# A change to a kernel

A Trainium2 kernel in Tile. Each change is traced through the code before it is run; then its result is given, and at the end why.

## The inputs

The reference program's inputs, by name, type and shape:

~~~text
x: float32 [2, 1024, 256]
ctx_1024: float32 [2, 154, 256]
mask_BxS2_bf1: bool [2, 154]
mask_Bx1xSxS2_if1: int32 [2, 1, 1024, 154]
L0_attn_W_DKV: float32 [256, 64]
L0_attn_W_UK: float32 [64, 256]
L0_attn_W_UV: float32 [64, 256]
L0_attn_W_UQ: float32 [256, 256]
L0_attn_W_O: float32 [256, 256]
L0_xattn_gm: float32 [256]
L0_xattn_bm: float32 [256]
L0_xattn_gl: float32 [256]
L0_xattn_bl: float32 [256]
L0_xattn_Wq: float32 [256, 1024]
L0_xattn_Wk: float32 [256, 1024]
L0_xattn_Wv: float32 [256, 1024]
L0_xattn_Wo: float32 [1024, 256]
L0_ffn_router_w: float32 [256, 8]
L0_ffn_router_b: float32 [8]
L0_ffn_expert_w: float32 [8, 256, 256]
L0_ffn_expert_b: float32 [8, 256]
L1_attn_Wqkv: float32 [768, 256]
L1_attn_bqkv: float32 [768]
L1_attn_Wproj: float32 [256, 256]
L1_attn_bproj: float32 [256]
L1_xattn_Wq: float32 [256, 256]
L1_xattn_bq: float32 [256]
L1_xattn_Wk: float32 [256, 256]
L1_xattn_bk: float32 [256]
L1_xattn_Wv: float32 [256, 256]
L1_xattn_bv: float32 [256]
L1_xattn_Wo: float32 [256, 256]
L1_xattn_bo: float32 [256]
L1_ffn_w_gate: int32 [768, 256]
L1_ffn_w_up: int32 [768, 256]
L1_ffn_w_down: int32 [256, 768]
L2_attn_in_proj_w: float32 [256, 1024]
L2_attn_conv_w: float32 [512, 4]
L2_attn_conv_b: float32 [512]
L2_attn_x_proj_w: float32 [512, 48]
L2_attn_dt_proj_w: float32 [16, 512]
L2_attn_dt_proj_b: float32 [512]
L2_attn_A_log: float32 [512, 16]
L2_attn_D: float32 [512]
L2_attn_out_proj_w: float32 [512, 256]
L2_attn_ln_g: float32 [256]
L2_attn_ln_b: float32 [256]
L2_attn_ff_w1: float32 [256, 1024]
L2_attn_ff_b1: float32 [1024]
L2_attn_ff_w2: float32 [1024, 256]
L2_attn_ff_b2: float32 [256]
L2_xattn_w_sim: float32 [768]
L2_xattn_b_sim: float32 [1]
L2_xattn_W_qv: float32 [1024, 256]
L2_xattn_b_qv: float32 [256]
L2_ffn_ln1_w: float32 [256]
L2_ffn_ln2_w: float32 [256]
L2_ffn_wq: float32 [256, 256]
L2_ffn_wk: float32 [256, 256]
L2_ffn_wv: float32 [256, 256]
L2_ffn_wo: float32 [256, 256]
L2_ffn_gate_w: float32 [8, 256]
L2_ffn_w1: float32 [8, 512, 256]
L2_ffn_w2: float32 [8, 256, 512]
L2_ffn_w3: float32 [8, 512, 256]
L3_attn_W_DQ: float32 [128, 16]
L3_attn_W_UQ: float32 [16, 128]
L3_attn_W_DKV: float32 [256, 16]
L3_attn_W_UKV: float32 [32, 256]
L3_attn_W_QR: float32 [64, 16]
L3_attn_W_KR: float32 [64, 16]
L3_attn_W_O: float32 [16, 16]
L3_attn_q_norm_w: float32 [16]
L3_attn_k_norm_w: float32 [16]
L3_xattn_Wq: float32 [256, 256]
L3_xattn_Wk: float32 [256, 256]
L3_xattn_Wv: float32 [256, 256]
L3_xattn_Wo: float32 [256, 256]
L3_xattn_bo: float32 [256]
L3_ffn_wq: float32 [256, 256]
L3_ffn_bq: float32 [256]
L3_ffn_wk: float32 [256, 256]
L3_ffn_bk: float32 [256]
L3_ffn_wv: float32 [256, 256]
L3_ffn_bv: float32 [256]
L3_ffn_wo: float32 [256, 256]
L3_ffn_bo: float32 [256]
L3_ffn_ln1_g: float32 [256]
L3_ffn_ln1_b: float32 [256]
L3_ffn_ln2_g: float32 [256]
L3_ffn_ln2_b: float32 [256]
L3_ffn_wr: float32 [256, 8]
L3_ffn_w1: float32 [8, 256, 1024]
L3_ffn_b1: float32 [8, 1024]
L3_ffn_w2: float32 [8, 1024, 256]
L3_ffn_b2: float32 [8, 256]
~~~

## The kernel

This version passes the check below. Parts that the changes do not touch are left out, as marked.

~~~python
from contextlib import ExitStack
import numpy as np
import concourse.bass as bass
import concourse.tile as tile
from concourse import bass_isa, mybir
F32 = mybir.dt.float32
I32 = mybir.dt.int32
U8 = mybir.dt.uint8
AF = mybir.ActivationFunctionType
ALU = mybir.AluOpType
AX = mybir.AxisListType
PSUM = bass.MemoryType.PSUM
P = 128
D = 256
B = 2
S = 1024
T = B * S
NT = T // P
BT = S // P
SC = 154
H = 16
DH = 16
E = 8
SLOT = 4608
WBUFS = 2
NEG = -1e30
# ... lines 27 to 48 left out
        at, where = 0, {}
# ... lines 50 to 102 left out
def _constants():
# ... lines 104 to 116 left out
    at, where = 0, {}
    for k, a in parts.items():
        where[k] = (at, at + a.shape[1])
        at += a.shape[1]
    return np.concatenate(list(parts.values()), axis=1).astype(np.float32), where
def _arrays(inputs):
    f = {k: np.asarray(v) for k, v in inputs.items()}
    arrays, where = {}, {}
# ... lines 125 to 134 left out
class Model:
    def __init__(self, ctx, tc, ap, where, order):
        self.tc, self.nc, self.ap, self.where, self.order = tc, tc.nc, ap, where, order
# ... lines 138 to 141 left out
        self.small = pool("small", 4)
        self.blocks = {}
# ... lines 144 to 148 left out
        w = where["const"]
        n = max(hi for _, hi in w.values())
        const = keep.tile([P, n], F32, name="const")
        nc.scalar.dma_start(out=const, in_=ap["const"])
        self.c = {k: const[:, lo:hi] for k, (lo, hi) in w.items()}
        self.ident = self.c["ident"]
        self.ctxT = keep.tile([P, B, 2, SC], F32, name="ctxT")
        nc.scalar.dma_start(out=self.ctxT.rearrange("p b k s -> p (b k s)"), in_=ap["ctxT"])
    def fetch(self, name):
        n = self.ap[name].shape[1]
        t = self.wpool.tile([P, SLOT], self.ap[name].dtype, name=f"w_{name}", tag="w")
        self.nc.sync.dma_start(out=t[:, :n], in_=self.ap[name])
        self.blocks[name] = t
    def weights(self, name, ahead=WBUFS):
        assert self.order[0] == name, (self.order, name)
        for other in self.order[:ahead]:
            if other not in self.blocks:
                self.fetch(other)
# ... lines 167 to 172 stand in the diff
            if scale is None:
                self.nc.scalar.copy(out, in_)
            else:
                self.nc.scalar.activation(out, in_, AF.Copy, scale=scale)
        elif scale is None:
            self.nc.vector.tensor_copy(out, in_)
        else:
            self.nc.vector.tensor_scalar(out, in_, scale, None, ALU.mult)
    def mm(self, out, pairs):
        for i, (lhsT, rhs) in enumerate(pairs):
            self.nc.tensor.matmul(out, lhsT, rhs, start=i == 0, stop=i == len(pairs) - 1)
    def norm(self, pool, src, dst, n, eps, rms=False, parts=P):
        nc = self.nc
        stats = pool.tile([P, n, 6], F32, name="stats")
        mv = pool.tile([P, n, 2], F32, name="mv")
        r = pool.tile([P, n], F32, name="rstd")
        e = pool.tile([P, 1], F32, name="eps")
        nc.vector.memset(e, eps)
        for t in range(n):
            nc.vector.bn_stats(stats[:parts, t, :], src[:parts, t, :])
            nc.vector.bn_aggr(mv[:parts, t, :], stats[:parts, t, :])
        var = mv[:parts, :, 1]
        if rms:
            sq = pool.tile([P, n], F32, name="sq")
            nc.vector.tensor_tensor(sq[:parts], mv[:parts, :, 0], mv[:parts, :, 0], ALU.mult)
            nc.vector.tensor_tensor(sq[:parts], sq[:parts], var, ALU.add)
            var = sq[:parts]
# ... lines 200 to 208 left out
    def transposed(self, psum, src, dst, n, tag="tp", g=None, b=None):
        nc = self.nc
        for c in range(2):
            for t0 in range(0, n, 4):
                m = min(4, n - t0)
                pt = psum.tile([P, 4, P], F32, name="tp", tag=tag)
                for t in range(m):
                    nc.tensor.transpose(pt[:, t, :], src[:, t0 + t, c * P : c * P + P], self.ident)
                o = dst[:, c, t0 * P : (t0 + m) * P]
# ... lines 218 to 220 left out
                elif g is not None:
                    nc.vector.tensor_scalar(o, i, g[:, c : c + 1], None, ALU.mult)
                else:
                    self.evac(o, i)
    def normed(self, pool, psum, eps=1e-5, g=None, b=None, rms=False, src=None, twice=False, t0=0, n=NT):
        xT = pool.tile([P, 2, n * P], F32, name="xT")
        with self.tc.tile_pool(name="xn", bufs=1) as xp:
            xn = xp.tile([P, n, D], F32, name="xn")
            self.norm(xp, (self.x if src is None else src)[:, t0 : t0 + n, :], xn, n, eps, rms)
            if twice:
                self.norm(xp, xn, xn, n, eps, rms)
            self.transposed(psum, xn, xT, n, g=g, b=b)
# ... lines 233 to 240 stand in the diff
        return cx
    def project_parts(self, pt_pool, sb, o, w, x, t, tag="pt"):
        nc = self.nc
        k = o.shape[1] // P
        held = {}
        def turned():
            pt = pt_pool.tile([P, 4, P], F32, name="onT", tag=tag)
            for c in range(k):
                nc.tensor.transpose(pt[:, c, :], o[:, c * P : c * P + P], self.ident)
            held["onT"] = onT = sb.tile([P, 4, P], F32, name="onT", bufs=2)
            self.evac(onT[:, :k, :], pt[:, :k, :])
        def projected():
            onT = held["onT"]
            po = pt_pool.tile([P, 4, P], F32, name="po", tag=tag).rearrange("p t q -> p (t q)")[:, :D]
            self.mm(po, [(onT[:, c, :], w[:, c * D : c * D + D]) for c in range(k)])
            nc.vector.tensor_tensor(x[:, t, :], x[:, t, :], po, ALU.add)
        return [turned, projected]
    def project_out(self, pt_pool, sb, o, w, x, t, tag="pt"):
        for part in self.project_parts(pt_pool, sb, o, w, x, t, tag):
            part()
    def normalised(self, pt_pool, sb, oT, h, d, tag="pt"):
        nc = self.nc
        pt = pt_pool.tile([P, h, 32], F32, name="otok", tag=tag)
        for ch in range(4):
            nc.tensor.transpose(pt[:, 4 * ch : 4 * ch + 4, :].rearrange("p h d -> p (h d)"), oT[:, ch, :], self.ident)
        rec = self.small.tile([P, h], F32, name="rec")
        nc.vector.reciprocal(rec, pt[:, :, d])
        on = sb.tile([P, h, d], F32, name="on", bufs=2)
        nc.vector.tensor_tensor(on, pt[:, :, :d], rec.unsqueeze(2).to_broadcast([P, h, d]), ALU.mult)
        return on.rearrange("p h d -> p (h d)")
    def finish(self, pt_pool, sb, oT, h, d, wo, x, t, tag="pt"):
        onf = self.normalised(pt_pool, sb, oT, h, d, tag)
        if wo is None:
            self.nc.vector.tensor_tensor(x[:, t, :], x[:, t, :], onf, ALU.add)
        else:
            self.project_out(pt_pool, sb, onf, wo, x, t, tag)
    def attention(self, b, qT, kT, v, causal, wo, x):
        nc, tc = self.nc, self.tc
        QB = 512
        QT = QB // P
        with ExitStack() as c:
# ... lines 282 to 284 left out
            po_pool = pool("att_o", 1, space=PSUM)
            steps = [(qb, ch) for qb in range(S // QB) for ch in range(4)]
            M = []
# ... lines 288 to 293 left out
            def score(s, lhs, rhs, j, ch, l0, l1, r0, r1):
                r = slice(32 * j, 32 * j + 32)
                nc.tensor.matmul(s, lhs[r, ch, l0:l1], rhs[r, ch, r0:r1], start=True, stop=True)
            def a_items(i):
                qb, ch = steps[i]
                out = []
                for t in range(QT):
                    qt = qb * QT + t
# ... lines 302 to 309 left out
            def a_matmul(item, j):
                i, t, half, k0, k1, hp, halves = item
                qb, ch = steps[i]
                if i not in mms:
                    mms[i] = self.small.tile([P, QT, 2, 4], F32, name="mm", bufs=3)
# ... lines 315 to 322 left out
            def m_columns(i):
                qb, ch = steps[i]
                mm, m = mms.pop(i), M[i % 2]
# ... lines 326 to 343 left out
                    pTs[i, kc] = sb.tile([P, 4, QB], F32, name="pT", bufs=6)
                h = 2 * hp + j
                s = pb.tile([P, QB], F32, name="sb", tag="sb")
# ... lines 347 to 352 left out
            def values(i, kcs):
                qb, ch = steps[i]
                last = nk(qb) - 1
                if kcs[0] == 0:
                    os[i] = po_pool.tile([P, QB], F32, name="o")
                for kc in kcs:
                    p = pTs.pop((i, kc))
                    n = (qb + 1) * QB - max(qb * QB, kc * P) if causal else QB
                    for j in range(4):
                        nc.tensor.matmul(os[i][32 * j : 32 * j + 32, QB - n :], v[:, kc, 4 * ch + j, :], p[:, j, :n],
                                         start=kc == 0, stop=kc == last)
                if kcs[-1] == last:
                    if ch == 0:
                        oTs[qb] = sb.tile([P, 4, QB], F32, name="oT")
                    nc.scalar.copy(oTs[qb][:, ch, :], os.pop(i))
            def finish(qb, t):
                oT = oTs[qb][:, :, t * P : t * P + P]
                at = b * BT + qb * QT + t
                held = []
                def first():
                    onf = self.normalised(pb, sb, oT, H, DH, tag="sb")
                    if wo is None:
                        nc.vector.tensor_tensor(x[:, at, :], x[:, at, :], onf, ALU.add)
                    else:
                        held.extend(self.project_parts(pb, sb, onf, wo, x, at, tag="sb"))
                return [first] + ([] if wo is None else [lambda: held[0](), lambda: held[1]()])
            LEAD, LAG, KB, FIN, STEP, GAP = 4, 3, 2, 3, 1, 2
# ... lines 380 to 402 left out
            with tc.manual_schedule():
                first = len(a_items(0)) + LEAD
# ... lines 405 to 410 left out
                for i, (qb, ch) in enumerate(steps):
                    B = b_items(i)
# ... lines 413 to 439 left out
    def heads_T(self, psum, dst, w, xT, c0, n, scale=None, bias=None, kparts=P):
        nc = self.nc
        for ch in range(w[0].shape[1] // P):
            for t0 in range(0, n, 512):
                t1 = min(n, t0 + 512)
                ps = psum.tile([P, 512], F32, name="hT", tag="tp")
                self.mm(ps[:, : t1 - t0], [(wk[:kparts, ch * P : ch * P + P], xk[:kparts, c0 + t0 : c0 + t1]) for wk, xk in zip(w, xT)])
                o = dst[:, ch, t0:t1]
                if bias is None:
                    self.evac(o, ps[:, : t1 - t0], scale)
                else:
                    nc.vector.tensor_scalar(o, ps[:, : t1 - t0], bias[:, ch : ch + 1], scale or 1.0, ALU.add, ALU.mult)
    def attend(self, name, make, wq, wk, wv, wo, x, causal=False, bq=None, bk=None, bv=None):
        nc, tc = self.nc, self.tc
        for b in range(B):
            with ExitStack() as c:
                sb = c.enter_context(tc.tile_pool(name=f"{name}{b}", bufs=1))
                qT = sb.tile([P, 4, S], F32, name="qT")
                kT = sb.tile([P, 4, S], F32, name="kT")
# ... lines 459 to 461 left out
                with tc.tile_pool(name=f"{name}{b}p", bufs=3, space=PSUM) as psum, tc.tile_pool(name=f"{name}{b}x", bufs=1) as xp:
# ... lines 463 to 466 left out
                    for t in range(BT):
                        pv = psum.tile([P, D], F32, name="pv", tag="tp")
                        self.mm(pv, [(xk[:, t * P : t * P + P], w[:kparts]) for xk, w in zip(kv, wv)])
                        pvh = pv.rearrange("p (h d) -> p h d", h=H)
                        if bv is None:
                            self.evac(v[:, t, :, :DH], pvh)
                        else:
                            nc.vector.tensor_tensor(v[:, t, :, :DH], pvh, bv.rearrange("p (h d) -> p h d", h=H), ALU.add)
                self.attention(b, qT, kT, v, causal, wo, x)
    def of_normed(self, **kw):
        def make(b, pool, psum):
            xT = self.normed(pool, psum, t0=b * BT, n=BT, **kw)
            chunks = [xT[:, k, :] for k in range(2)]
            return chunks, chunks
        return make
    def L0_attn(self):
        w = self.weights("b0")
        def make(b, pool, psum):
            xT = self.normed(pool, psum, t0=b * BT, n=BT)
            ckv = pool.tile([64, S], F32, name="ckv")
            for t0 in range(0, S, 512):
                ps = psum.tile([64, 512], F32, name="c", tag="tp")
                self.mm(ps, [(w["dkv"][:, k * 64 : k * 64 + 64], xT[:, k, t0 : t0 + 512]) for k in range(2)])
                self.evac(ckv[:, t0 : t0 + 512], ps)
            return [xT[:, k, :] for k in range(2)], [ckv]
# ... lines 492 to 664 stand in the diff
        first = sb.tile([P, NT], F32, name="first")
        nc.vector.tensor_reduce(mx, v, AX.X, ALU.max)
        nc.vector.tensor_tensor(hot, v, bc(mx), ALU.is_equal)
        nc.vector.tensor_tensor(hot, hot, self.c["desc"].unsqueeze(1).to_broadcast([P, NT, E]), ALU.mult)
        nc.vector.tensor_reduce(first, hot, AX.X, ALU.max)
        nc.vector.tensor_tensor(hot, hot, bc(first), ALU.is_equal)
    def softmax8(self, sb, v, out):
        nc = self.nc
        bc = lambda a: a.unsqueeze(2).to_broadcast([P, NT, E])
        r = sb.tile([P, NT], F32, name="smr")
        nc.vector.tensor_reduce(r, v, AX.X, ALU.max)
        nc.vector.tensor_tensor(out, v, bc(r), ALU.subtract)
        nc.scalar.activation(out, out, AF.Exp)
        nc.vector.tensor_reduce(r, out, AX.X, ALU.add)
        nc.vector.reciprocal(r, r)
        nc.vector.tensor_tensor(out, out, bc(r), ALU.mult)
    def logits(self, psum, sb, xT, w):
        pl = psum.tile([P, NT, E], F32, name="logits", tag="tp")
        for t in range(NT):
            self.mm(pl[:, t, :], [(xT[:, k, t * P : t * P + P], w[:, k * E : k * E + E]) for k in range(2)])
# ... lines 685 to 687 left out
    def queues(self, psum, sb, hot):
        nc = self.nc
        N = 2 * NT
# ... lines 691 to 693 left out
        pt = psum.tile([P, N, E], F32, name="ptot", tag="tp")
        nc.tensor.matmul(pt.rearrange("p n e -> p (n e)"), self.c["ones"], flat, start=True, stop=True)
        tot, sums = sb.tile([P, N, E], F32, name="tot"), [sb.tile([P, N, E], F32, name=f"sum{i}") for i in range(2)]
        nc.vector.tensor_copy(tot, pt)
        src, step, i = tot, 1, 0
        while step < N:
            dst = sums[i]
            nc.vector.tensor_tensor(dst[:, step:, :], src[:, step:, :], src[:, : N - step, :], ALU.add)
            nc.vector.tensor_copy(dst[:, :step, :], src[:, :step, :])
            src, step, i = dst, 2 * step, 1 - i
# ... lines 704 to 707 left out
    def sitting(self, psum, sb, rows, cols):
        nc = self.nc
        ps = psum.tile([P, cols], F32, name="sit", tag="tp")
        for i, row in enumerate(rows):
# ... lines 712 to 718 left out
            at = sb.tile([P, NT, P], F32, name="at_p")
# ... lines 720 to 735 left out
        for t0 in range(0, NT, 4):
# ... lines 737 to 744 left out
    def L0_ffn(self):
        nc, tc = self.nc, self.tc
        w = self.weights("b2")
        with tc.tile_pool(name="l0f", bufs=1) as sb, tc.tile_pool(name="l0f_p", bufs=4, space=PSUM) as psum:
# ... lines 749 to 760 left out
                    po = psum.tile([P, 512], F32, name="po", tag="tp")
# ... lines 762 to 767 left out
        with tc.tile_pool(name="l1a", bufs=1) as sb, tc.tile_pool(name="l1a_p", bufs=4, space=PSUM) as psum:
            xT = self.normed(sb, psum)
            qkv = sb.tile([P, B, BT, 3 * D], F32, name="qkv")
# ... lines 771 to 774 left out
                        ps = psum.tile([P, 512], F32, name="qkv", tag="tp")[:, : c1 - c0]
# ... lines 776 to 805 left out
        tail = SC - P
# ... lines 807 to 809 left out
            qT = sb.tile([P, 2, T], F32, name="qT")
# ... lines 811 to 831 left out
                        pv = psum.tile([P, D], F32, name="pv", tag="tp")
# ... lines 833 to 875 left out
                pT = sb.tile([P, 2, 4, P], F32, name="pT", bufs=3)
                for k, n in enumerate((P, tail)):
                    pt = pt_pool.tile([P, 4, P], F32, name="pt", tag="pt")
# ... lines 879 to 891 left out
                    held["oT", t] = oT = sb.tile([P, 4, P], F32, name="oT", bufs=2)
                    self.evac(oT, o)
            def finish(t):
                self.finish(pt_pool, sb, held.pop(("oT", t)), H, DH, w["o"], self.x, t)
# ... lines 896 to 913 left out
    def ffn(self, psum, sb, xT, w1, w2, x, w3=None, b1=None, act=AF.Silu, gate=None):
# ... lines 915 to 935 left out
                po = psum.tile([P, D], F32, name="po", tag="pt")
# ... lines 937 to 941 left out
        for t0 in range(0, T + 512, 512):
# ... lines 943 to 948 left out
        with tc.tile_pool(name="l1f", bufs=1) as sb, tc.tile_pool(name="l1f_p", bufs=4, space=PSUM) as psum:
# ... lines 950 to 957 left out
    def L2_ffn(self):
# ... lines 959 to 961 left out
        with tc.tile_pool(name="l2f", bufs=1) as sb:
            h = sb.tile([P, NT, D], F32, name="h0")
            with tc.tile_pool(name="l2f_n", bufs=1) as np_:
# ... lines 965 to 967 left out
    def L2_experts(self, w, h):
# ... lines 969 to 971 left out
        with ExitStack() as c:
# ... lines 973 to 986 left out
            with tc.tile_pool(name="l2e_r", bufs=1) as rp, tc.tile_pool(name="l2e_q", bufs=4, space=PSUM) as psum:
# ... lines 988 to 990 left out
                    xn = rp.tile([P, 4, D], F32, name="xn", bufs=2)
                    self.norm(rp, h[:, t0 : t0 + 4, :], xn, 4, 1e-5, rms=True)
                    nc.sync.dma_start(out=xs.rearrange("(n p) d -> p n d", p=P)[:, t0 : t0 + 4, :], in_=xn)
                    xT = rp.tile([P, 2, 4 * P], F32, name="xT", bufs=2)
# ... lines 995 to 1020 left out
                row = rp.tile([P, 2 * NT], F32, name="row")
# ... lines 1022 to 1070 left out
            def turn_h(j):
                ha = held.pop(("h", j))
                pt = psum.tile([P, 4, P], F32, name="hT", tag="tr")
                for k in range(4):
                    nc.tensor.transpose(pt[:, k, :], ha[:, k * P : k * P + P], self.ident)
                hT = fp.tile([P, 4, P], F32, name="hT", bufs=2)
                nc.scalar.copy(hT, pt)
                held["hT", j] = hT
            def down_part(j):
                hT, e = held.pop(("hT", j)), held.pop(("e", j))
                po = psum.tile([P, D], F32, name="po")
# ... lines 1082 to 1102 left out
                for i in range(2):
                    yg = fp.tile([P, D], F32, name="yg", bufs=8)
                    self.gathered(yg, yd, out_of[:, i * NT + t : i * NT + t + 1])
                    x = self.x[:, t, :]
                    nc.vector.scalar_tensor_tensor(x, yg, gates[i][:, t : t + 1], x, ALU.mult, ALU.add)
    def L2_xattn(self):
        nc, tc = self.nc, self.tc
        w = self.weights("b8")
        tail = SC - P
        ws = w["ws"]
        wq = [w["w"][:, k * D : k * D + D] for k in range(8)]
        with ExitStack() as c:
# ... lines 1115 to 1121 stand in the diff
            self.transposed(psum, xn, xT, NT)
            rhs = sb.tile([P, B, 2, SC], F32, name="rhs")
            row = sb.tile([P, B, SC], F32, name="row")
            w2 = sb.tile([P, 2, P], F32, name="w2")
            for k in range(2):
                nc.vector.tensor_scalar(w2[:, k, :], self.c["ones"], ws[:, 2 + k : 3 + k], None, ALU.mult)
            for b in range(B):
                for k in range(2):
                    nc.vector.tensor_scalar(rhs[:, b, k, :], self.ctxT[:, b, k, :], ws[:, 4 + k : 5 + k], ws[:, k : k + 1], ALU.mult, ALU.add)
                pr = psum.tile([P, SC], F32, name="row", tag="tp")
                self.mm(pr, [(w2[:, k, :], self.ctxT[:, b, k, :]) for k in range(2)])
                nc.vector.tensor_scalar(row[:, b, :], pr, w["bs"], None, ALU.add)
            mx = sb.tile([P, NT], F32, name="mx")
            hqT = sb.tile([P, 2, T], F32, name="hqT")
            for t0 in range(0, NT, 4):
                b = t0 // BT
                s = sb.tile([P, 4, SC], F32, name="s", bufs=2)
                for t in range(4):
                    psx = psum.tile([P, SC], F32, name="sim", tag="tp")
                    self.mm(psx, [(xT[:, k, (t0 + t) * P : (t0 + t + 1) * P], rhs[:, b, k, :]) for k in range(2)])
                    nc.vector.tensor_tensor(s[:, t, :], psx, row[:, b, :], ALU.add)
                bc = lambda a: a.unsqueeze(2).to_broadcast([P, 4, SC])
                nc.vector.tensor_reduce(mx[:, t0 : t0 + 4], s, AX.X, ALU.max)
                nc.vector.tensor_tensor(s, s, bc(mx[:, t0 : t0 + 4]), ALU.subtract)
                nc.scalar.activation(s, s, AF.Exp)
                den = self.small.tile([P, 4], F32, name="den4")
# ... lines 1148 to 1150 left out
                pT = sb.tile([P, 2, 4 * P], F32, name="pT", bufs=2)
                for k, n in enumerate((P, tail)):
                    pt = psum.tile([P, 4, P], F32, name="pt", tag="tp")
# ... lines 1154 to 1160 left out
            top = sb.tile([P, B], F32, name="top")
# ... lines 1162 to 1183 left out
            for t in range(NT):
                po = psum.tile([P, D], F32, name="po", tag="tp")
# ... lines 1186 to 1191 left out
    def L3_attn(self):
        nc, tc = self.nc, self.tc
        w = self.weights("b11")
        with ExitStack() as c:
            sb = c.enter_context(tc.tile_pool(name="l3a", bufs=1))
            bd = sb.tile([P, 4, 8, DH], F32, name="bd")
            with tc.tile_pool(name="l3a_w", bufs=1) as wp, tc.tile_pool(name="l3a_wp", bufs=2, space=PSUM) as psum:
# ... lines 1199 to 1215 left out
            eps = sb.tile([P, 1], F32, name="eps")
            nc.vector.memset(eps, 1.1920929e-07)
            for b in range(B):
                with ExitStack() as cb:
                    hp = cb.enter_context(tc.tile_pool(name=f"l3a{b}", bufs=1))
                    qT = hp.tile([P, 4, S], F32, name="qT")
                    kT = hp.tile([P, 4, S], F32, name="kT")
# ... lines 1223 to 1225 left out
                    with tc.tile_pool(name=f"l3a{b}x", bufs=1) as xp, tc.tile_pool(name=f"l3a{b}p", bufs=4, space=PSUM) as psum:
# ... lines 1227 to 1233 left out
                                py = psum.tile([P, 4, 8, DH], F32, name="py", tag="tp")
# ... lines 1235 to 1252 left out
                                    pt = psum.tile([P, 4, P], F32, name="pt", tag="tp")
# ... lines 1254 to 1257 left out
    def L3_ffn(self):
# ... lines 1259 to 1261 left out
        with ExitStack() as top_stack:
# ... lines 1263 to 1268 left out
            with tc.tile_pool(name="l3f_n", bufs=1) as np_:
# ... lines 1270 to 1274 left out
                xn = sb.tile([P, NT, D], F32, name="xn")
                xT = sb.tile([P, 2, T], F32, name="xT")
# ... lines 1277 to 1294 left out
                row = sb.tile([P, 2 * NT, E], F32, name="row")
# ... lines 1296 to 1300 left out
                at, kept, r = [sb.tile([P, 2 * NT], F32, name=n) for n in ("at", "kept", "r")]
# ... lines 1302 to 1342 left out
                        po = psum.tile([P, D], F32, name="po", tag="pt")
# ... lines 1344 to 1352 left out
    def L2_attn(self):
        nc, tc = self.nc, self.tc
        w = self.weights("b6", ahead=1)
        with ExitStack() as stack:
# ... lines 1357 to 1367 left out
            with tc.tile_pool(name="l2a_f", bufs=1) as fp, tc.tile_pool(name="l2a_fp", bufs=4, space=PSUM) as psum:
# ... lines 1369 to 1371 left out
    def mamba(self, w, A, mo_hbm):
        nc, tc = self.nc, self.tc
        C, TB = 4, 512
        QT = TB // P
        ident, ones = self.ident, self.c["ones"]
# ... lines 1377 to 1386 left out
            eps = sb.tile([P, 1], F32, name="eps")
# ... lines 1388 to 1398 left out
            bank = lambda name: pp.tile([P, TB], F32, name=name, tag="bank")
# ... lines 1400 to 1402 left out
                stats = sb.tile([P, QT, 6], F32, name="stats")
                mv = sb.tile([P, QT, 2], F32, name="mv")
# ... lines 1405 to 1407 left out
                    xTs[b, t0] = sb.tile([P, 2, TB], F32, name="xT", bufs=3)
# ... lines 1409 to 1412 left out
                def scaled():
                    xn = tmp("xn").rearrange("p c s -> p (c s)").rearrange("p (t d) -> p t d", t=QT)
                    held.append(xn)
                    nc.vector.reciprocal(r, r)
                    m = mv[:, :, 0]
                    nc.vector.scalar_tensor_tensor(m, m, -1.0, r, ALU.mult, ALU.mult)
                    for t in range(QT):
                        nc.scalar.activation(xn[:, t, :], x[:, t, :], AF.Identity, bias=mv[:, t, 0:1], scale=r[:, t : t + 1])
                def turned(k):
                    held.append(bank("pt"))
                    pt = held[-1]
                    for t in range(QT):
                        nc.tensor.transpose(pt[:, t * P : t * P + P], held[0][:, t, k * P : k * P + P], ident)
# ... lines 1426 to 1455 left out
                def spread(half):
                    if half == 0:
                        banks["d"] = bank("pd")
                    for k in (2 * half, 2 * half + 1):
                        nc.tensor.matmul(banks["d"], w["xp"][:, k * P : k * P + P], us[i, k - k % 2][:, k % 2, :], start=k == 0, stop=k == 3)
# ... lines 1461 to 1535 left out
                def project_out(t):
                    r = b * S + t0 + t * P
                    m = sb.tile([P, 2, D], F32, name="m", bufs=1)
                    nc.scalar.copy(m.rearrange("p t d -> p (t d)"), held.pop())
                    nc.sync.dma_start(out=mo_hbm[r : r + 2 * P, :].rearrange("(t p) d -> p t d", p=P), in_=m)
# ... lines 1541 to 1650 left out
def build(tc, ap, where, out, stages=tuple(STAGES)):
# ... lines 1652 to 1662 left out
    arrays, where = _arrays(inputs)
# ... lines 1664 to 1671 left out
~~~

## The check

Each version is built for the chip and then run in the instruction-level simulator with its race detector on. The run must end, and the outputs must be finite and agree with the reference within bounds. A version can fail by a data race, a semaphore race, a deadlock, NaN or inf, wrong values, a read of memory that it has not written, or a refusal by the build. The simulator fills memory that was never written with NaN and refuses most reads of bytes that still belong to an earlier tile. Tile gives a tile its slot at its first write; tiles of one tag take their slots in the order in which the code first writes them, while other ready work may be reordered; a deadlock over slots is found when the kernel is built. The race detector takes semaphore waits and drains, with what follows from them, as order. Queue order serves between TensorE's matmuls and transposes, except in the row-tile case below; on another engine it does not order a compute instruction's write after an earlier compute instruction's read, whatever the distance. It also counts as data races, when nothing orders them, two engines on one PSUM bank and 32-partition quadrant, reads included; two matmuls from different row tiles of one tiling mode into one bank and quadrant; and two Pool instructions in which different Q7 cores both read or both write the same 16 partitions, the cores being counted from each operand's start partition. A wait on an engine's compute instruction covers its earlier compute instructions. Most reads of SBUF or PSUM bytes last written under another tensor's name are refused, padding included.

## Change 1, to the kernel above

~~~diff
--- before.py
+++ after.py
@@ -167,6 +167,9 @@
         self.order.pop(0)
         t = self.blocks.pop(name)
         return {k: t[:, lo:hi] for k, (lo, hi) in self.where[name].items()}
+    def peek(self, name):
+        t = self.blocks[name]
+        return {k: t[:, lo:hi] for k, (lo, hi) in self.where[name].items()}
     def evac(self, out, in_, scale=None):
         self.turn += 1
         if self.turn % 2:
@@ -233,8 +236,8 @@
         return xT
     def add_row(self, x, row):
         self.nc.gpsimd.tensor_tensor(x, x, row.unsqueeze(1).to_broadcast([P, NT, D]), ALU.add)
-    def context(self, pool):
-        cx = pool.tile([P, B, 2, D], F32, name="cx")
+    def context(self, make):
+        cx = make()
         for b in range(B):
             self.nc.scalar.dma_start(out=cx[:, b, 0, :], in_=self.ap["ctx"][b * SC : b * SC + P, :])
             self.nc.scalar.dma_start(out=cx[: SC - P, b, 1, :], in_=self.ap["ctx"][b * SC + P : b * SC + SC, :])
@@ -492,173 +495,264 @@
         self.attend("l0a", make, [w["uq"][:, :512], w["uq"][:, 512:]], [w["uk"]], [w["uv"]], w["o"], self.x, causal=True)
     def L0_xattn(self):
         nc, tc = self.nc, self.tc
-        w = self.weights("b1_0")
+        NH, NC, tail = 8, BT + 2, SC - P
+        calls = [(i, b) for i in range(2) for b in range(B)]
+        ws = [self.weights("b1_0"), self.peek("b1_1")]
+        todo = [(2 * qp + t, pair) for qp in range(BT // 2) for pair in range(NH // 2) for t in range(2)]
+        N = len(todo)
         with ExitStack() as top:
-            sb = top.enter_context(tc.tile_pool(name="l0x", bufs=1))
+            pool = lambda name, bufs, **kw: top.enter_context(tc.tile_pool(name=name, bufs=bufs, **kw))
+            sb = pool("l0x", 1)
             bias = sb.tile([P, B, SC], F32, name="bias")
             xfT = sb.tile([P, 2, B, SC], F32, name="xfT")
-            with tc.tile_pool(name="l0x_p", bufs=3, space=PSUM) as psum, tc.tile_pool(name="l0x_c", bufs=1) as cp:
-                cx = self.context(cp)
+            xTs = [sb.tile([P, 2, S], F32, name=f"xT{b}") for b in range(B)]
+            xn = sb.tile([P, 4, D], F32, name="xn")
+            mv = sb.tile([P, NT, 2], F32, name="mv")
+            r = sb.tile([P, 2, NT], F32, name="r")
+            ps = pool("per_s", 2, space=PSUM)
+            pt_pool = pool("per_t", 2, space=PSUM)
+            po_pool = pool("per_o", 1, space=PSUM)
+            gl, bl = ws[0]["gl"], ws[0]["bl"]
+            def scaled(b, t, xn=xn):
+                at = b * BT + t
+                nc.vector.tensor_scalar(xn[:, t % 4, :], self.x[:, at, :], mv[:, at, 0:1], r[:, 0, at : at + 1], ALU.subtract, ALU.mult)
+            def turned_in(b, t0, k, xn=xn):
+                pt = pt_pool.tile([P, 4, P], F32, name="tp", tag="pt")
+                for t in range(4):
+                    nc.tensor.transpose(pt[:, t, :], xn[:, t, k * P : k * P + P], self.ident)
+                nc.vector.tensor_scalar(xTs[b][:, k, t0 * P : t0 * P + 512], pt.rearrange("p t q -> p (t q)"), gl[:, k : k + 1],
+                                        bl[:, k : k + 1], ALU.mult, ALU.add)
+            spare = lambda: sb.tile([P, S + SC], F32, name="p", bufs=4)[:, : 4 * D]
+            with tc.tile_pool(name="l0x_c", bufs=1) as cp:
+                stats = cp.tile([P, NT, 6], F32, name="stats")
+                e = cp.tile([P, 1], F32, name="eps")
+                nc.vector.memset(e, 1e-5)
+                for t in range(NT):
+                    nc.vector.bn_stats(stats[:, t, :], self.x[:, t, :])
+                    nc.vector.bn_aggr(mv[:, t, :], stats[:, t, :])
+                var = mv[:, :, 1]
+                nc.scalar.activation(r[:, 0, :], var, AF.Sqrt, bias=e)
+                nc.vector.reciprocal(r[:, 0, :], r[:, 0, :])
+                nc.vector.tensor_tensor(r[:, 1, :], r[:, 0, :], r[:, 0, :], ALU.mult)
+                nc.vector.tensor_tensor(r[:, 1, :], r[:, 1, :], var, ALU.mult)
+                nc.scalar.activation(r[:, 1, :], r[:, 1, :], AF.Sqrt, bias=e)
+                nc.vector.reciprocal(r[:, 1, :], r[:, 1, :])
+                nc.vector.tensor_tensor(r[:, 0, :], r[:, 0, :], r[:, 1, :], ALU.mult)
+                for t0, xn0 in ((0, xn), (4, spare().rearrange("p (t d) -> p t d", t=4))):
+                    for t in range(t0, t0 + 4):
+                        scaled(0, t, xn0)
+                    for k in range(2):
+                        turned_in(0, t0, k, xn0)
+                cx = self.context(lambda: spare().rearrange("p (b t d) -> p b t d", b=B, t=2))
                 m8 = cp.tile([P, B * SC], U8, name="m8")
                 nc.scalar.dma_start(out=m8, in_=self.ap["m1"].to_broadcast([P, B * SC]))
-                xT = self.normed(sb, psum, g=w["gl"], b=w["bl"], twice=True)
                 bf = bias.rearrange("p b s -> p (b s)")
                 nc.vector.tensor_copy(bf, m8)
-                nc.vector.tensor_scalar(bf, bf, -1.0, -NEG, ALU.add, ALU.mult)
+                nc.vector.tensor_scalar(bf, bf, -1.0, NEG, ALU.add, ALU.mult)
                 self.norm(cp, cx[:, :, 0, :], cx[:, :, 0, :], B, 1e-5)
                 self.norm(cp, cx[:, :, 1, :], cx[:, :, 1, :], B, 1e-5, parts=SC - P)
                 for b in range(B):
                     for k in range(2):
-                        pt = psum.tile([P, SC], F32, name="cT", tag="tp")
+                        pt = pt_pool.tile([P, SC], F32, name="cT", tag="pt")
                         nc.tensor.transpose(pt[:, :P], cx[:, b, 0, k * P : k * P + P], self.ident)
-                        nc.tensor.transpose(pt[:, P:SC], cx[: SC - P, b, 1, k * P : k * P + P], self.ident[: SC - P, : SC - P])
-                        nc.vector.tensor_scalar(xfT[:, k, b, :], pt, w["gm"][:, k : k + 1], w["bm"][:, k : k + 1], ALU.mult, ALU.add)
-            for i in range(2):
-                if i:
-                    w = self.weights("b1_1")
-                for b in range(B):
-                    self.perceive(b, w, [xT[:, k, :] for k in range(2)], [xfT[:, k, b, :] for k in range(2)], bias[:, b, :])
-    def perceive(self, b, w, lat, feat, bias):
-        nc, tc = self.nc, self.tc
-        NH = 8
-        NC = BT + 2
-        tail = SC - P
-        wt = {n: [w[n][:, k * 512 : k * 512 + 512] for k in range(2)] for n in "qkv"}
-        with ExitStack() as c:
-            pool = lambda name, bufs, **kw: c.enter_context(tc.tile_pool(name=name, bufs=bufs, **kw))
-            sb = pool("per", 1)
-            qT = sb.tile([P, 4, S], F32, name="qT")
-            kT = sb.tile([P, 4, S + SC], F32, name="kT")
-            v = sb.tile([P, NC, 512], F32, name="v")
-            with tc.tile_pool(name="per_p", bufs=3, space=PSUM) as psum:
-                self.heads_T(psum, qT, wt["q"], lat, b * S, S, 0.125)
-                self.heads_T(psum, kT[:, :, :S], wt["k"], lat, b * S, S)
-                self.heads_T(psum, kT[:, :, S:], wt["k"], feat, 0, SC)
-                for t in range(NC):
+                        nc.tensor.transpose(pt[:, P:SC], cx[:tail, b, 1, k * P : k * P + P], self.ident[:tail, :tail])
+                        nc.vector.tensor_scalar(xfT[:, k, b, :], pt, ws[0]["gm"][:, k : k + 1], ws[0]["bm"][:, k : k + 1], ALU.mult, ALU.add)
+            held = {}
+            def projections(c):
+                i, b = calls[c]
+                w = {n: [ws[i][n][:, k * 512 : k * 512 + 512] for k in range(2)] for n in "qkv"}
+                lat, feat = [xTs[b][:, k, :] for k in range(2)], [xfT[:, k, b, :] for k in range(2)]
+                def tile(name, shape):
+                    if (name, c) not in held:
+                        held[name, c] = sb.tile(shape, F32, name=name)
+                    return held[name, c]
+                def heads(name, n, ch, src, c0, c1, at, scale):
+                    dst = tile(name, [P, 4, n])
+                    pt = pt_pool.tile([P, 512], F32, name="hT", tag="pt")[:, : c1 - c0]
+                    self.mm(pt, [(wk[:, ch * P : ch * P + P], xk[:, c0:c1]) for wk, xk in zip(w[name[0]], src)])
+                    self.evac(dst[:, ch, at : at + c1 - c0], pt, scale)
+                def values_of(t):
                     n = P if t < NC - 1 else tail
-                    pv = psum.tile([P, 512], F32, name="pv", tag="tp")
-                    src, c0 = (lat, b * S + t * P) if t < BT else (feat, (t - BT) * P)
-                    self.mm(pv[:n], [(xk[:, c0 : c0 + n], wk) for xk, wk in zip(src, wt["v"])])
+                    v = tile("v", [P, NC, 512])
+                    pv = pt_pool.tile([P, 512], F32, name="pv", tag="pt")
+                    src, c0 = (lat, t * P) if t < BT else (feat, (t - BT) * P)
+                    self.mm(pv[:n], [(xk[:, c0 : c0 + n], wk) for xk, wk in zip(src, w["v"])])
                     self.evac(v[:n, t, :], pv[:n])
-            ps = pool("per_s", 2, space=PSUM)
-            pt_pool = pool("per_t", 2, space=PSUM)
-            po_pool = pool("per_o", 1, space=PSUM)
-            todo = [(qt, pair) for qt in range(BT) for pair in range(NH // 2)]
-            held = {}
-            def score(qt, pair, j, s, k0, k1):
-                r = slice(64 * j, 64 * j + 64)
-                nc.tensor.matmul(s, qT[r, pair, qt * P : qt * P + P], kT[r, pair, k0:k1], start=True, stop=True)
-            def latents(qt, pair):
-                s1 = [ps.tile([P, S], F32, name="s1") for _ in range(2)]
-                for k0 in range(0, S, 512):
-                    for j in range(2):
-                        score(qt, pair, j, s1[j][:, k0 : k0 + 512], k0, k0 + 512)
-                if pair == 0:
-                    held["den", qt] = sb.tile([P, 2, NH], F32, name="den", bufs=3)
-                held["s", qt, pair] = s1
-                held["p", qt, pair] = [sb.tile([P, S + SC], F32, name="p", bufs=5) for _ in range(2)]
-            def features(qt, pair, j):
-                s2 = ps.tile([P, SC], F32, name="s2", bufs=1)
-                score(qt, pair, j, s2, S, S + SC)
-                held["s2", qt, pair, j] = s2
-            def maximum(qt, pair, j):
-                s1, s2, p = held["s", qt, pair][j], held.pop(("s2", qt, pair, j)), held["p", qt, pair][j]
-                m1 = self.small.tile([P, 1], F32, name="m1")
-                nc.vector.tensor_reduce(m1, s1, AX.X, ALU.max)
-                m2 = self.small.tile([P, 1], F32, name="m2")
-                nc.vector.tensor_tensor_reduce(p[:, S:], s2, bias, 1.0, m1, ALU.add, ALU.max, accum_out=m2)
-                m = self.small.tile([P, 1], F32, name="m")
-                nc.vector.tensor_scalar(m, m2, -1.0, None, ALU.mult)
-                held["m", qt, pair, j] = m
-            def exponentials(qt, pair, j):
-                s1, p, m, den = held["s", qt, pair][j], held["p", qt, pair][j], held.pop(("m", qt, pair, j)), held["den", qt]
-                h = 2 * pair + j
-                nc.scalar.activation(p[:, :S], s1, AF.Exp, bias=m, accum_out=den[:, 0, h : h + 1])
-                nc.scalar.activation(p[:, S:], p[:, S:], AF.Exp, bias=m, accum_out=den[:, 1, h : h + 1])
-            def turned(qt, pair, i):
-                p = held["p", qt, pair]
-                pt = pt_pool.tile([P, 4, P], F32, name="pt", tag="pt")
-                for k in range(4):
-                    if i < 4:
-                        j, kc, n = i // 2, 4 * (i % 2) + k, P
+                qk = []
+                for ch in range(4):
+                    for t0 in (0, 512):
+                        qk.append(lambda ch=ch, t0=t0: heads("qT", S, ch, lat, t0, t0 + 512, t0, -0.125))
+                        qk.append(lambda ch=ch, t0=t0: heads("kT", S + SC, ch, lat, t0, t0 + 512, t0, None))
+                    qk.append(lambda ch=ch: heads("kT", S + SC, ch, feat, 0, SC, S, None))
+                return qk, [lambda t=t: values_of(t) for t in range(NC)]
+            def unit(c, u):
+                i, b = calls[c]
+                qt, pair = todo[u]
+                d, t = u // 2, u % 2
+                def score(s, j, k0, k1):
+                    r = slice(64 * j, 64 * j + 64)
+                    nc.tensor.matmul(s, held["qT", c][r, pair, qt * P : qt * P + P], held["kT", c][r, pair, k0:k1], start=True, stop=True)
+                def scores():
+                    held["p", c, u] = [sb.tile([P, S + SC], F32, name="p", bufs=4) for _ in range(2)]
+                    held["m", c, u] = [self.small.tile([P, 3], F32, name="m") for _ in range(2)]
+                    if t == 0:
+                        held["den", c, d] = sb.tile([P, 2, 2, 2], F32, name="den", bufs=4)
+                    held["s", c, u] = s1 = [ps.tile([P, S], F32, name="s1") for _ in range(2)]
+                    features(0)
+                    for k0 in range(0, S, 512):
+                        for j in (1, 0):
+                            score(s1[j][:, k0 : k0 + 512], j, k0, k0 + 512)
+                    least_of_features(0)
+                    features(1)
+                def features(j):
+                    held["s2"] = s2 = ps.tile([P, SC], F32, name="s2", bufs=1)
+                    score(s2, j, S, S + SC)
+                def least_of_features(j):
+                    p, m = [held[k, c, u][j] for k in ("p", "m")]
+                    nc.vector.tensor_tensor_reduce(p[:, S:], held.pop("s2"), bias[:, b, :], 1.0, 3e38, ALU.add, ALU.min, accum_out=m[:, 0:1])
+                def least(j):
+                    s1, m = [held[k, c, u][j] for k in ("s", "m")]
+                    nc.vector.tensor_reduce(m[:, 1:2], s1, AX.X, ALU.min)
+                    nc.vector.tensor_tensor(m[:, 2:3], m[:, 0:1], m[:, 1:2], ALU.min)
+                def of_latents(j):
+                    s1, p, m = [held[k, c, u][j] for k in ("s", "p", "m")]
+                    nc.scalar.activation(p[:, :S], s1, AF.Exp, bias=m[:, 2:3], scale=-1.0, accum_out=held["den", c, d][:, 0, t, j : j + 1])
+                def of_features(j):
+                    p, m = [held[k, c, u][j] for k in ("p", "m")]
+                    nc.scalar.activation(p[:, S:], p[:, S:], AF.Exp, bias=m[:, 2:3], scale=-1.0, accum_out=held["den", c, d][:, 1, t, j : j + 1])
+                def turned(k4):
+                    p = held["p", c, u]
+                    pt = pt_pool.tile([P, 4, P], F32, name="pt", tag="pt")
+                    for k in range(4):
+                        if k4 < 4:
+                            j, kc, n = k4 // 2, 4 * (k4 % 2) + k, P
+                        else:
+                            j, kc = k % 2, BT + k // 2
+                            n = P if kc < NC - 1 else tail
+                        nc.tensor.transpose(pt[:n, k, :], p[j][:, kc * P : kc * P + n], self.ident)
+                    held["pt", k4] = pt
+                def copied(k4, copy):
+                    pt = held.pop(("pt", k4))
+                    if ("pT", c, d) not in held:
+                        held["pT", c, d] = sb.tile([P, NC, 2, 2, P], F32, name="pT", bufs=2)
+                    pT = held["pT", c, d]
+                    if k4 < 4:
+                        copy(pT[:, 4 * (k4 % 2) : 4 * (k4 % 2) + 4, k4 // 2, t, :], pt)
                     else:
-                        j, kc = k % 2, BT + k // 2
-                        n = P if kc < NC - 1 else tail
-                    nc.tensor.transpose(pt[:n, k, :], p[j][:, kc * P : kc * P + n], self.ident)
-                held["pt", qt, pair, i] = pt
-            def copied(qt, pair, i, copy):
-                pt = held.pop(("pt", qt, pair, i))
-                if ("pT", qt, pair) not in held:
-                    held["pT", qt, pair] = sb.tile([P, NC, 2, P], F32, name="pT", bufs=3)
-                pT = held["pT", qt, pair]
-                if i < 4:
-                    copy(pT[:, 4 * (i % 2) : 4 * (i % 2) + 4, i // 2, :], pt)
-                else:
-                    copy(pT[:, NC - 2, :, :], pt[:, :2, :])
-                    copy(pT[:tail, NC - 1, :, :], pt[:tail, 2:, :])
-                    del held["p", qt, pair], held["s", qt, pair]
-            def values(qt, pair, k0, k1):
-                if pair == 0 and k0 == 0:
-                    held["o", qt] = po_pool.tile([P, 4, P], F32, name="o", tag="o")
-                o, pT = held["o", qt], held["pT", qt, pair]
+                        copy(pT[:, NC - 2, :, t, :], pt[:, :2, :])
+                        copy(pT[:tail, NC - 1, :, t, :], pt[:tail, 2:, :])
+                return scores, least_of_features, least, of_latents, of_features, turned, copied
+            def values(c, d, k0, k1):
+                i, b = calls[c]
+                qt, pair = todo[2 * d]
+                if k0 == 0:
+                    held["o"] = po_pool.tile([P, 2 * P], F32, name="o")
+                o, pT, v = held["o"], held["pT", c, d], held["v", c]
                 for k in range(k0, k1):
                     n = P if k < NC - 1 else tail
                     for j in range(2):
                         h = 2 * pair + j
-                        nc.tensor.matmul(o[64 * j : 64 * j + 64, pair, :], v[:n, k, h * 64 : h * 64 + 64], pT[:n, k, j, :],
-                                         start=k == 0, stop=k == NC - 1)
-                if k1 == NC:
-                    del held["pT", qt, pair]
-                    if pair == 3:
-                        held["oT", qt] = oT = sb.tile([P, 4, P], F32, name="oT", bufs=2)
-                        nc.scalar.copy(oT, o)
-            def finish(qt):
-                oT, den = held.pop(("oT", qt)), held.pop(("den", qt))
-                del held["o", qt]
-                pt = pt_pool.tile([P, NH, 64], F32, name="otok", tag="pt")
-                for ch in range(4):
-                    nc.tensor.transpose(pt[:, 2 * ch : 2 * ch + 2, :].rearrange("p h d -> p (h d)"), oT[:, ch, :], self.ident)
-                rec = self.small.tile([P, NH], F32, name="rec")
-                nc.vector.tensor_tensor(rec, den[:, 0, :], den[:, 1, :], ALU.add)
+                        nc.tensor.matmul(o[64 * j : 64 * j + 64, :], v[:n, k, h * 64 : h * 64 + 64],
+                                         pT[:n, k, j, :, :].rearrange("p t q -> p (t q)"), start=k == 0, stop=k == NC - 1)
+            def over(c, d):
+                den = held.pop(("den", c, d))
+                held["rec", d] = rec = self.small.tile([P, 2, 2], F32, name="rec4")
+                nc.vector.tensor_tensor(rec, den[:, 0], den[:, 1], ALU.add)
                 nc.vector.reciprocal(rec, rec)
-                on = sb.tile([P, NH, 64], F32, name="on", bufs=2)
-                nc.vector.tensor_tensor(on, pt, rec.unsqueeze(2).to_broadcast([P, NH, 64]), ALU.mult)
-                self.project_out(pt_pool, sb, on.rearrange("p h d -> p (h d)"), w["o"], self.x, b * BT + qt)
+            def spread(d):
+                rec = held.pop(("rec", d))
+                held["recT"] = pt = pt_pool.tile([P, 2, P], F32, name="recT", tag="pt")
+                for t in range(2):
+                    for j in range(2):
+                        nc.tensor.matmul(pt[64 * j : 64 * j + 64, t, :], rec[:, t, j : j + 1].to_broadcast([P, 64]), self.ident, start=True, stop=True)
+            def values_out(c, d):
+                i, b = calls[c]
+                qt, pair = todo[2 * d]
+                if pair == 0:
+                    held["oT", c, qt] = sb.tile([P, 4, 2 * P], F32, name="oT", bufs=2)
+                nc.scalar.copy(held["oT", c, qt][:, pair, :], held.pop("o"))
+            def divided(c, d):
+                qt, pair = todo[2 * d]
+                o = held["oT", c, qt][:, pair, :]
+                nc.vector.tensor_tensor(o, o, held.pop("recT").rearrange("p t q -> p (t q)"), ALU.mult)
+                if pair == 3:
+                    later.extend([lambda t=t: finish(c, qt, t) for t in range(2)])
+            def finish(c, qt, t):
+                i, b = calls[c]
+                oT = held["oT", c, qt]
+                pt = pt_pool.tile([P, D], F32, name="po", tag="pt")
+                self.mm(pt, [(oT[:, k, t * P : t * P + P], ws[i]["o"][:, k * D : k * D + D]) for k in range(4)])
+                x = self.x[:, b * BT + qt + t, :]
+                nc.vector.tensor_tensor(x, x, pt, ALU.add)
             dve, act = nc.vector.tensor_copy, nc.scalar.copy
-            for i in range(len(todo) + 2):
-                now, one, two = [todo[k] if 0 <= k < len(todo) else None for k in (i, i - 1, i - 2)]
+            later = []
+            def slot(c, u, more):
+                now = unit(c, u) if u < N else None
+                one = unit(c, u - 1) if 0 < u <= N else None
+                d, half = (u - 3) // 2, (u - 3) % 2
+                pv = (lambda k0, k1: values(c, d, 5 * half + k0, 5 * half + k1)) if 0 <= d < N // 2 else lambda k0, k1: None
+                if half == 0 and 0 <= d < N // 2:
+                    over(c, d)
+                if half == 0 and 0 < d <= N // 2:
+                    spread(d - 1)
+                    divided(c, d - 1)
+                elif later:
+                    later.pop(0)()
                 if now:
-                    latents(*now)
-                    features(*now, 0)
+                    scores, least_of_features, least, of_latents, of_features = now[:5]
+                    scores()
                 if one:
-                    turned(*one, 0)
-                    turned(*one, 1)
-                    copied(*one, 1, act)
+                    turned, copied = one[5:]
+                    turned(0)
+                    copied(0, act)
+                    turned(1)
+                    copied(1, act)
                 if now:
-                    maximum(*now, 0)
-                    exponentials(*now, 0)
+                    least(0)
+                    of_latents(0)
+                    least_of_features(1)
+                    least(1)
+                    of_latents(1)
+                for f in more[: len(more) // 2]:
+                    f()
+                pv(0, 3)
                 if one:
-                    copied(*one, 0, dve)
-                if two:
-                    values(*two, 0, 5)
+                    turned(2)
+                    copied(2, dve)
+                pv(3, 5)
+                if one:
+                    turned(3)
+                    turned(4)
                 if now:
-                    features(*now, 1)
-                    maximum(*now, 1)
+                    of_features(0)
+                    of_features(1)
                 if one:
-                    turned(*one, 2)
-                    copied(*one, 2, dve)
-                if two:
-                    values(*two, 5, NC)
-                if one:
-                    turned(*one, 3)
-                    copied(*one, 3, act)
-                if now:
-                    exponentials(*now, 1)
-                if one:
-                    turned(*one, 4)
-                    copied(*one, 4, dve)
-                if two and two[1] == 3:
-                    finish(two[0])
+                    copied(3, act)
+                    copied(4, dve)
+                for f in more[len(more) // 2 :]:
+                    f()
+                if 0 <= d < N // 2 and half:
+                    values_out(c, d)
+            with tc.manual_schedule():
+                qk, vs = projections(0)
+                for f in qk:
+                    f()
+                for c in range(len(calls)):
+                    nqk, nvs = projections(c + 1) if c + 1 < len(calls) else ([], [])
+                    for u in range(N + 4):
+                        more = {0: vs[:4], 1: vs[4:7], 2: vs[7:], N: nqk[:4], N + 1: nqk[4:12], N + 2: nqk[12:]}.get(u, [])
+                        if c == 0 and u == 3:
+                            for t0 in (0, 4):
+                                for t in (t0, t0 + 2):
+                                    later.append(lambda t=t: (scaled(1, t), scaled(1, t + 1)))
+                                for k in range(2):
+                                    later.append(lambda t0=t0, k=k: turned_in(1, t0, k))
+                        if calls[c] == (1, 0) and u == 8:
+                            self.weights("b1_1")
+                        slot(c, u, more)
+                    vs = nvs
+                while later:
+                    later.pop(0)()
     def first_max(self, sb, v, mx, hot):
         nc = self.nc
         bc = lambda a: a.unsqueeze(2).to_broadcast([P, NT, E])
@@ -1115,7 +1209,7 @@
             pool = lambda name, bufs, **kw: c.enter_context(tc.tile_pool(name=name, bufs=bufs, **kw))
             sb = pool("l2x", 1)
             psum = pool("l2x_p", 4, space=PSUM)
-            cx = self.context(sb)
+            cx = self.context(lambda: sb.tile([P, B, 2, D], F32, name="cx"))
             xn = sb.tile([P, NT, D], F32, name="xn")
             xT = sb.tile([P, 2, T], F32, name="xT")
             self.norm(sb, self.x, xn, NT, 1e-5)
~~~

### Trace

1. The hunks, in order.
- `peek`: views of a block in `self.blocks`, tag "w", without popping it.
- `context(make)`: the caller makes `cx`; ScalarE-queue DMAs fill it.
- `L0_xattn` set-up: pool `l0x` holds `bias`, `xfT`, `xT0/1`, `xn`, `mv`, `r`; PSUM pools `per_s`, `per_t`, `per_o` open for the whole layer; `spare()` borrows tag "p" (bufs 4); the mask constant changes sign.
- `projections`: `qT`, `kT`, `v`, one slot each; q scale -0.125.
- `unit`: minimum instead of maximum; tags "s1", "s2", "p", "m", "den", "pT".
- `values`, `over`, `spread`, `divided`: two query tiles at once, `finish` one; tags "o", "pt", "oT".
- `slot` and the loop under `manual_schedule`; `weights("b1_1")` at c=2, u=8.
- `L2_xattn`: the same `cx` tile, through a lambda.

2. Weights. `weights("b1_0")` fetches `order[:2]` before the pop, so `peek("b1_1")` finds its block. At c=2, u=8, `weights("b1_1")` fetches the next block into a "w" slot, which needs b1_0 released. The last reader of b1_0 is `finish(1, 6, 1)`. `divided(1, 15)` runs at u=35 (d=16, half 0) and queues two finishes. They pop at c=2, u=0 (d=-2, half 1) and u=1 (d=-1, test `0 < d` false). Both precede u=8, so no cycle forms.

3. PSUM. "s1" is 4 KiB, 2 banks × 2 = 4; "s2" 1; "pt" 2; "o" 1 KiB padded to 1. The total is 8 of 8.

4. SBUF in `l0x`, bytes per partition, new against old (`l0x` + `per`).
- New: bias 1232, xfT 2464, xTs 16384, xn 4096, mv+r 256, p 4×4712=18848, qT 16384, kT 18848, v 20480, pT 2×20480=40960, oT 2×4096=8192, den about 128. Sum 148272.
- Old: 1232+2464+16384+16384+18848+20480, p 23560, pT 30720, oT 4096, on 4096, onT 4096, den 192. Sum 142552.
- Growth is about 5.6 KiB, plus `l0x_c` near 1 KiB. Weights 2×18432 and `x` 16384 bring it to about 198 KiB, before `ctxT` (2464), `const` and `small`. The Trainium skill, SBUF — State Buffer, gives about 208 KiB usable. The size of `const` is left out, so the total cannot be formed. Does another layer bound it? `attention` holds pT 6×8192, qT, kT, v and oT at about 112 KiB, which is smaller and bounds nothing. This stays open.

5. Arithmetic. Scores are s' = -s. The mask gives (m8-1)·(-1e30): +1e30 where masked, 0 elsewhere. `p[:, S:]` = s2' + bias, and `m[:, 2]` = min over both parts = -max. Exp(-1·s' + m) = exp(s - max), and masked entries give exp(-1e30) = 0. For the double norm, the first output has mean 0 and variance var·r0², so the factor r0·r1 matches `twice=True`. `mv` and `r` are taken before any `finish` writes `x`.

6. Does `scaled(1, ·)` read updated rows? It reads tiles 8..15, which only calls with b=1 update. The eight items queued at c=0, u=3 pop when `spread` does not run: u=3, 4, 6, 8, 10, 12, 14, 16. `divided(0, 3)` at u=11 appends its finishes behind them. `xn` is written, transposed twice, then rewritten, in FIFO order. `xTs[1]` is complete by u=16, and `nqk` first reads it at u=32.

7. Tag "p". The two `spare` tiles are written in their first 1024 columns and read only there. `cx[:, b, 1]` is written and read on 26 partitions. Unit 0 takes slots 3 and 4. Unit 1 needs the spares, whose readers all lie in the set-up. In slot u, `scores` writes p(u)[0] through `least_of_features(0)`, and p(u-2) was last read by `turned(4)` in slot u-1. Four slots suffice. Both parts of p(u) are written in slot u, before `turned` in u+1.

8. Row tiles and banks. The check counts two matmuls from different row tiles of one tiling mode into one bank and quadrant as a race when nothing orders them. `features(0)` uses rows 0..63 into s2, and `features(1)` uses rows 64..127 into a new s2 tile in the same bank. The new tile waits for `least_of_features(0)`, which waited on the first matmul. Next slot, `features(0)` waits likewise on `least_of_features(1)`. s1[0] and s1[1] are separate tiles, each with a single j. s1[1] is now written first. Both previous s1 tiles are released by `of_latents` in slot u-1, so the reversed order blocks nothing.

9. Tag "pt", two slots, in slot order. recT is read by `divided` at once, and `po` likewise. Each `turned(0..2)` is followed by its copy. `turned(3)` and `turned(4)` hold both slots, then `copied(3)` and `copied(4)` free them before the second half of `more`. Each `more` item evacuates its own tile. At most two are live.

10. `values` indices. Unit u is turned in slot u+1, so pT(d) is complete after slot 2d+2. `pv` for d runs at u=2d+3 (k 0..4) and 2d+4 (k 5..9). pT(d+1) starts at 2d+3 and pT(d+2) at 2d+5, after the last read of pT(d), so two slots hold. For d=15 the slots are 33 and 34, and `divided` follows at 35. Both j groups use start at k=0 in partitions 0..63 and 64..127. The Trainium skill, PSUM — Partial Sum Buffer, states that groups in different quadrants of a bank are independent. At k=9 only 26 partitions are read, those that `copied(4)` wrote.

11. Single-slot `qT`, `kT`, `v`. The last score is at u=31 and `nqk` begins at u=32. The 20 items split 4, 8, 8. v(c) is last read at u=34 and v(c+1) is written at u=0..2, before `pv` at u=3.

12. `den`, `rec`, `oT`. den(d) is complete after slot 2d+1 and `over` reads it at 2d+3. `spread(d)` at 2d+5 follows `values_out(d)` at 2d+4. `held["rec", d]` is set for d while d-1 is popped. In `spread`, out[m, q] = Σk rec[k]·I[k, q] = rec[q], which matches o's layout (head rows, t then q columns). oT(qt=0) is released at u=20 in call 0 (finishes at 18 and 20), and oT(qt=4) is first written at d=8, u=20, by `values_out` at the end of that slot. The pop comes first in the slot.

13. Operands. `divided` has one PSUM input. The stationary operand of `spread` has step 0 in its free dimension, and the Trainium skill does not say whether that is allowed. `tensor_tensor_reduce` now takes the immediate 3e38 as its seed, a finite fp32 value; its builder is not printed.

14. Weighing. No certain fault was found. Two possible build refusals remain: the SBUF total in step 4 and the broadcast operand in step 13. The riskiest new access is the shared s2 bank across row tiles, closed by `least_of_features(0)` standing before `features(1)`. The forecast is a pass, with a refusal by the build as the main alternative.

Verdict before the run: it passes the check (chance of passing: 62 in 100).

### Result

The version passed the check. It also gave the right result on a Trainium2 chip.

## Why change 1 passed

A near version failed with a data race:

~~~text
PsumBankConflict: PSUM bank conflict (core 0): PE WRITE(s2_4304) and the earlier PE WRITE(s2_4304) both use PSUM bank 0, partitions 0-31, and nothing orders them: the earlier instruction is PE instruction #1513 and engine PE is only synchronized with PE instructions through #1508. PSUM collision: two Tensor Engine matmuls from different row tiles (stationary operands at SBUF partitions 0 and 64, tiling mode 64x128) write the same PSUM bank quadrant (partitions 0-127 and 0-127) without ordering. The PE array runs different row tiles of one tiling mode concurrently; on trn2 this is NRT error 1004 (PSUM_COLLISION) at 4 or more fp32 columns per matmul and silently wrong sums at 1-2 columns.
[cut]
~~~

From that version to this one (the hunks that bear on the fault; 4 others are left out):

~~~diff
--- before.py
+++ after.py
@@ -594,27 +594,31 @@
                     nc.tensor.matmul(s, held["qT", c][r, pair, qt * P : qt * P + P], held["kT", c][r, pair, k0:k1], start=True, stop=True)
                 def scores():
-                    held["s2", c, u] = s2 = ps.tile([P, 2, SC], F32, name="s2", bufs=1)
-                    for j in range(2):
-                        score(s2[:, j, :], j, S, S + SC)
+                    held["p", c, u] = [sb.tile([P, S + SC], F32, name="p", bufs=4) for _ in range(2)]
+                    held["m", c, u] = [self.small.tile([P, 3], F32, name="m") for _ in range(2)]
+                    if t == 0:
+                        held["den", c, d] = sb.tile([P, 2, 2, 2], F32, name="den", bufs=4)
                     held["s", c, u] = s1 = [ps.tile([P, S], F32, name="s1") for _ in range(2)]
+                    features(0)
                     for k0 in range(0, S, 512):
-                        for j in range(2):
+                        for j in (1, 0):
                             score(s1[j][:, k0 : k0 + 512], j, k0, k0 + 512)
-                    if pair == 0:
-                        held["den", c, qt] = sb.tile([P, 2, NH], F32, name="den", bufs=4)
-                    held["p", c, u] = [sb.tile([P, S + SC], F32, name="p", bufs=4) for _ in range(2)]
-                    held["m", c, u] = [self.small.tile([P, 2], F32, name="m") for _ in range(2)]
+                    least_of_features(0)
+                    features(1)
+                def features(j):
+                    held["s2"] = s2 = ps.tile([P, SC], F32, name="s2", bufs=1)
+                    score(s2, j, S, S + SC)
+                def least_of_features(j):
+                    p, m = [held[k, c, u][j] for k in ("p", "m")]
+                    nc.vector.tensor_tensor_reduce(p[:, S:], held.pop("s2"), bias[:, b, :], 1.0, 3e38, ALU.add, ALU.min, accum_out=m[:, 0:1])
                 def least(j):
-                    s1, s2, p, m = [held[k, c, u] for k in ("s", "s2", "p", "m")]
-                    nc.vector.tensor_reduce(m[j][:, 0:1], s1[j], AX.X, ALU.min)
-                    nc.vector.tensor_tensor_reduce(p[j][:, S:], s2[:, j, :], bias[:, b, :], 1.0, m[j][:, 0:1], ALU.add, ALU.min, accum_out=m[j][:, 1:2])
+                    s1, m = [held[k, c, u][j] for k in ("s", "m")]
+                    nc.vector.tensor_reduce(m[:, 1:2], s1, AX.X, ALU.min)
+                    nc.vector.tensor_tensor(m[:, 2:3], m[:, 0:1], m[:, 1:2], ALU.min)
                 def of_latents(j):
                     s1, p, m = [held[k, c, u][j] for k in ("s", "p", "m")]
-                    h = 2 * pair + j
-                    nc.scalar.activation(p[:, :S], s1, AF.Exp, bias=m[:, 1:2], scale=-1.0, accum_out=held["den", c, qt][:, 0, h : h + 1])
+                    nc.scalar.activation(p[:, :S], s1, AF.Exp, bias=m[:, 2:3], scale=-1.0, accum_out=held["den", c, d][:, 0, t, j : j + 1])
                 def of_features(j):
                     p, m = [held[k, c, u][j] for k in ("p", "m")]
-                    h = 2 * pair + j
-                    nc.scalar.activation(p[:, S:], p[:, S:], AF.Exp, bias=m[:, 1:2], scale=-1.0, accum_out=held["den", c, qt][:, 1, h : h + 1])
+                    nc.scalar.activation(p[:, S:], p[:, S:], AF.Exp, bias=m[:, 2:3], scale=-1.0, accum_out=held["den", c, d][:, 1, t, j : j + 1])
                 def turned(k4):
                     p = held["p", c, u]
~~~

The tightest place is the feature scores of `unit`: `score` uses rows `slice(64 * j, 64 * j + 64)`, so j=0 and j=1 are different row tiles, and "s2" has `bufs=1`, one bank.

The rule comes from the check and the message: two matmuls from different row tiles of one tiling mode into one bank and quadrant need a wait or an explicit drain between them, and queue order does not supply it. The Trainium skill, PSUM — Partial Sum Buffer, agrees.

The near version wrote both halves of one tile, `ps.tile([P, 2, SC], F32, name="s2", bufs=1)`, back to back with `score(s2[:, j, :], j, S, S + SC)`. The message names `s2_4304` twice, stationary operands at partitions 0 and 64, which matches those two matmuls.

The passing version makes a new tile per j in `features`, and places `least_of_features(0)` before `features(1)`. The second tile gets the single slot only after that VectorE read, which waited on the first matmul. `least_of_features(1)` does the same for the next unit's `features(0)`. The kernel before the change was protected alike: `maximum(*now, 0)` read "s2" before `features(*now, 1)`. The `s1[j]` tiles each take one j and are live together in separate banks.

The trace in hindsight. The forecast was right. Step 8 decided it, naming the "s2" bank and the read that orders the two row tiles. A recount bears out step 12: the eight queued items pop at u=3, 4, 6, 8, 10, 12, 14 and 16, so the finishes pop at u=18 and u=20. Step 4 rested on the left-out size of `const`, and step 13 on the unprinted builder. The pass settles both: the space fits, and the step-0 stationary operand and the 3e38 seed build.

To carry over. When a change moves matmuls whose operands start at different SBUF partitions (here 0 and 64), check whether two of them write one PSUM bank and quadrant. Look for a waited access between them, such as a read that frees a one-slot tile.
